# A change to a kernel

A Trainium2 kernel in Tile for eight cores. Each change is traced through the code before it is run; then its result is given, and at the end why.

## The inputs

From the reference program:

~~~python
kernel_name = 'mk_seq_postln_d1_jaxref_r4_12b041'
~~~

The reference program's inputs, by name, type and shape, before any split over the cores:

~~~text
L0_attn_x: bfloat16 [4, 1024, 512]
L0_attn_Wq: bfloat16 [512, 512]
L0_attn_Wk: bfloat16 [512, 32]
L0_attn_Wv: bfloat16 [512, 32]
L0_attn_Wo: bfloat16 [512, 512]
L0_attn_bo: bfloat16 [512]
L0_ffn_gate_w: bfloat16 [512, 1536]
L0_ffn_up_w: bfloat16 [512, 1536]
L0_ffn_down_w: bfloat16 [1536, 512]
L0_ffn_gate_scale: bfloat16 [1536]
L0_ffn_up_scale: bfloat16 [1536]
L0_ffn_down_scale: bfloat16 [512]
~~~

## The kernel

This version passes the check below.

~~~python
from contextlib import ExitStack
import numpy as np
import ml_dtypes
import concourse.bass as bass
import concourse.tile as tile
from concourse import mybir
BF = mybir.dt.bfloat16
F32 = mybir.dt.float32
U16 = mybir.dt.uint16
ALU = mybir.AluOpType
ACT = mybir.ActivationFunctionType
AX = mybir.AxisListType
BIG = -1.0e9
GROUPS = [list(range(8))]
def input_shard_spec():
    return {
        "L0_attn_x": (("core_a", "core_b"), None, None),
        "L0_ffn_gate_w": ("core_a", ("core_b", "hbm")),
        "L0_ffn_up_w": ("core_a", ("core_b", "hbm")),
        "L0_ffn_down_w": (("core_b", "hbm"), "core_a"),
        "L0_ffn_gate_scale": (("core_b", "hbm"),),
        "L0_ffn_up_scale": (("core_b", "hbm"),),
        "L0_ffn_down_scale": ("core_a",),
    }
def _bf(a):
    return np.ascontiguousarray(np.asarray(a, np.float32).astype(ml_dtypes.bfloat16))
def _tables():
    pos = np.arange(-128, 1024).astype(np.float32)
    inv = np.exp(-np.log(np.float32(10000.0)) * (np.arange(0, 16, 2).astype(np.float32) / 16))
    th = pos[None, :] * inv.astype(np.float32)[:, None]
    cos = np.ones((32, 1152), np.float32)
    sin = np.zeros((32, 1152), np.float32)
    cos[0:8] = np.cos(th)
    cos[8:16] = np.cos(th)
    sin[0:8] = -np.sin(th)
    sin[8:16] = np.sin(th)
    cs = np.stack([np.tile(cos, (4, 1)), np.tile(sin, (4, 1))], axis=1)
    swap = np.zeros((128, 128), np.float32)
    for p in range(128):
        d = p % 32
        q = p + 8 if d < 8 else (p - 8 if d < 16 else p)
        swap[q, p] = 1.0
    ident = np.eye(128, dtype=np.float32)
    r = np.arange(32)
    low = np.where(r[:, None] <= r[None, :], BIG, 0.0)
    high = np.where(r[:, None] > r[None, :], BIG, 0.0)
    strips = np.tile(np.concatenate([low.T, high.T], axis=1), (4, 1))
    win0 = np.zeros((2, 128, 160), np.float32)
    for h in range(2):
        for t in range(4):
            w = np.zeros((32, 160), np.float32)
            w[:, 0:32] = low.T
            w[:, 128:160] = high.T
            if h == 0:
                w[:, : 128 - 32 * t] = BIG
            win0[h, 32 * t:32 * t + 32] = w
    mcon = np.zeros((128, 16), np.float32)
    for t in range(4):
        for j in range(16):
            k = 16 * (t % 2) + j
            mcon[32 * t:32 * t + 32, j] = high[k] if t < 2 else low[k]
            if t == 0 and j == 0:
                mcon[0:32, 0] = BIG
    sel = np.zeros((128, 5, 128), np.float32)
    for t in range(4):
        sel[32 * t:32 * t + 16, t, :] = 1.0
        sel[32 * t:32 * t + 16, 4, 32 * t:32 * t + 32] = 1.0
        for k in range(1, 32):
            sel[32 * (k // 16) + 16 + k % 16, t, 96 + k] = 1.0
        for k in range(32):
            sel[64 + 32 * (k // 16) + 16 + k % 16, 4, 32 * t + k] = 1.0
    sel0 = np.stack([sel, sel])
    for t in range(4):
        for c in range(4):
            if c < 3 - t:
                sel0[0, 16, t, 32 * c:32 * c + 32] = 1.0
    sel0[0, 16, 4, :] = 1.0
    blk = np.zeros((128, 4), np.float32)
    for t in range(4):
        blk[32 * t:32 * t + 32, t] = 1.0
    first = np.concatenate([ident, swap, blk], axis=1)
    static = np.concatenate([strips, mcon, sel.reshape(128, -1)], axis=1)
    dyn = np.concatenate([win0, sel0.reshape(2, 128, -1)], axis=2)
    dyn = np.transpose(dyn, (1, 0, 2)).reshape(128, -1)
    return _bf(cs.reshape(128, -1)), _bf(first), _bf(static), _bf(dyn)
def kernel(tc, ins, outs):
    nc = tc.nc
    out = outs[0]
    x = ins["L0_attn_x"]
    cs_np, fi_np, st_np, dy_np = _tables()
    cs_d = nc.inline_tensor(cs_np, name="cs_tab")
    fi_d = nc.inline_tensor(fi_np, name="fi_tab")
    st_d = nc.inline_tensor(st_np, name="st_tab")
    dy_d = nc.inline_tensor(dy_np, name="dy_tab")
    NST = st_np.shape[1]
    NDY = dy_np.shape[1] // 2
    pid = nc.sync.partition_id()
    half = pid % 2
    with (
        tc.sbuf_pool(name="const", bufs=1) as cp,
        tc.sbuf_pool(name="work", bufs=2) as wp,
        tc.psum_pool(name="psS", bufs=3) as psS,
        tc.psum_pool(name="psA", bufs=2) as psA,
        tc.psum_pool(name="psF", bufs=2) as psF,
        tc.psum_pool(name="psY", bufs=1) as psY,
        ExitStack() as stack,
    ):
        nhalf = cp.tile([128, 1], F32, name="nhalf")
        nc.gpsimd.memset(nhalf[:], -0.5)
        warm = cp.tile([128, 1], F32, name="warm")
        nc.gpsimd.memset(warm[:], 1.0)
        warm2 = cp.tile([128, 1], F32, name="warm2")
        nc.gpsimd.tensor_tensor(warm2[:], warm[:], nhalf[:], op=ALU.pow)
        warm3 = cp.tile([128, 1], F32, name="warm3")
        nc.scalar.activation(warm3[:], warm[:], ACT.Exp)
        xs = cp.tile([128, 5, 512], BF, name="xs")
        x0 = x[0]
        fi = cp.tile([128, 260], BF, name="fi")
        nc.scalar.dma_start(out=fi[:], in_=fi_d[:, :])
        wraw = cp.tile([128, 2304], BF, name="wraw")
        nc.scalar.dma_start(out=wraw[:, 0:768].rearrange("p (c i) -> p c i", c=2),
                            in_=ins["L0_ffn_gate_w"].rearrange("(c p) i -> p c i", p=128))
        nc.scalar.dma_start(out=wraw[:, 768:1536].rearrange("p (c i) -> p c i", c=2),
                            in_=ins["L0_ffn_up_w"].rearrange("(c p) i -> p c i", p=128))
        scl = cp.tile([128, 1024], BF, name="scl")
        nc.scalar.dma_start(out=scl[:, 0:384], in_=ins["L0_ffn_gate_scale"][:].partition_broadcast(128))
        nc.scalar.dma_start(out=scl[:, 384:768], in_=ins["L0_ffn_up_scale"][:].partition_broadcast(128))
        nc.sync.dma_start(out=xs[:, 0, :], in_=x0[bass.ds(half * 384, 128), :])
        for k in range(2):
            nc.sync.dma_start(
                out=xs[:, 1 + 2 * k:3 + 2 * k, :],
                in_=x0[bass.ds(half * 512 + 256 * k, 256), :].rearrange("(n p) c -> p n c", p=128))
        wk = cp.tile([128, 4, 32], BF, name="wk")
        nc.sync.dma_start(out=wk[:], in_=ins["L0_attn_Wk"].rearrange("(c p) o -> p c o", p=128))
        wq = cp.tile([128, 4, 512], BF, name="wq")
        nc.sync.dma_start(out=wq[:], in_=ins["L0_attn_Wq"].rearrange("(c p) o -> p c o", p=128))
        cs = cp.tile([128, 2, 640], BF, name="cs")
        nc.sync.dma_start(out=cs[:], in_=cs_d[:, :].rearrange("p (a t) -> p a t", a=2)[:, :, bass.ds(half * 512, 640)])
        dy = cp.tile([128, NDY], BF, name="dy")
        nc.sync.dma_start(out=dy[:], in_=dy_d[:, bass.ds(half * NDY, NDY)])
        st = cp.tile([128, NST], BF, name="st")
        nc.sync.dma_start(out=st[:], in_=st_d[:, :])
        nc.sync.dma_start(out=wraw[:, 1536:2304].rearrange("p (c i) -> p c i", c=3),
                          in_=ins["L0_ffn_down_w"].rearrange("(c p) i -> p c i", p=128))
        nc.sync.dma_start(out=scl[:, 768:1024], in_=ins["L0_ffn_down_scale"][:].partition_broadcast(128))
        wv = cp.tile([128, 4, 32], BF, name="wv")
        nc.sync.dma_start(out=wv[:], in_=ins["L0_attn_Wv"].rearrange("(c p) o -> p c o", p=128))
        wo = cp.tile([128, 4, 512], BF, name="wo")
        nc.sync.dma_start(out=wo[:], in_=ins["L0_attn_Wo"].rearrange("(c p) o -> p c o", p=128))
        bo = cp.tile([128, 512], BF, name="bo")
        nc.sync.dma_start(out=bo[:], in_=ins["L0_attn_bo"][:].partition_broadcast(128))
        ident, swap, blkb = fi[:, 0:128], fi[:, 128:256], fi[:, 256:260]
        strips = st[:, 0:64].rearrange("p (a k) -> p a k", a=2)
        mcon = st[:, 64:80]
        sel = st[:, 80:720].rearrange("p (s k) -> p s k", s=5)
        win0 = dy[:, 0:160]
        sel0 = dy[:, 160:800].rearrange("p (s k) -> p s k", s=5)
        blk = cp.tile([128, 4], F32, name="blk")
        nc.vector.tensor_copy(blk[:], blkb)
        every = cp.tile([128, 4, 8, 512], BF, name="every")
        wgu = cp.tile([128, 8, 1536], BF, name="wgu")
        wdn = cp.tile([128, 8, 768], BF, name="wdn")
        cc = stack.enter_context(tc.collective(replica_groups=GROUPS, shared_outs=[wgu[:], wdn[:], every[:]], sems=6))
        xT = cp.tile([128, 4, 640], BF, name="xT")
        def xpose(n):
            pt = psA.tile([128, 4, 128], BF, name="pt", tag="A")
            for c in range(4):
                nc.tensor.transpose(pt[:, c, :], xs[:, n, c * 128:(c + 1) * 128], ident)
            (nc.vector.tensor_copy if n % 2 else nc.scalar.copy)(xT[:, :, n * 128:(n + 1) * 128], pt[:])
        def rope(dst, src_ps, cosv, sinv, shape):
            n = int(np.prod(shape))
            v = (lambda a: a) if len(shape) == 1 else (lambda a: a.rearrange("p (g t) -> p g t", g=shape[0]))
            raw = wp.tile([128, n], BF, name=f"raw{n}")
            nc.scalar.copy(raw[:], src_ps)
            rp = psY.tile([128, 512], F32, name="rp", tag="Y")
            nc.tensor.matmul(rp[:, 0:n], lhsT=swap, rhs=raw[:], start=True, stop=True)
            t1 = wp.tile([128, n], BF, name=f"t1{n}")
            nc.vector.tensor_tensor(v(t1[:]), v(raw[:]), cosv, op=ALU.mult)
            t2 = wp.tile([128, n], BF, name=f"t2{n}")
            nc.vector.tensor_tensor(v(t2[:]), v(rp[:, 0:n]), sinv, op=ALU.mult)
            nc.vector.tensor_tensor(dst, v(t1[:]), v(t2[:]), op=ALU.add)
        wk4 = cp.tile([128, 4, 4, 32], BF, name="wk4")
        kT = cp.tile([128, 640], BF, name="kT")
        kTz = cp.tile([128, 4, 640], BF, name="kTz")
        qT = cp.tile([128, 4, 4, 128], BF, name="qT")
        va = cp.tile([128, 17, 33], BF, name="va")
        vb = cp.tile([128, 4, 4, 33], BF, name="vb")
        def kproj(a, n):
            kp = psF.tile([128, 512], F32, name="kp", tag="F")
            for c in range(4):
                nc.tensor.matmul(kp[:, 0:n], lhsT=wk4[:, c].rearrange("p a b -> p (a b)"),
                                 rhs=xT[:, c, a:a + n], start=(c == 0), stop=(c == 3))
            rope(kT[:, a:a + n], kp[:, 0:n], cs[:, 0, a:a + n], cs[:, 1, a:a + n], (n,))
            for h in range(4):
                nc.scalar.activation(kTz[:, h, a:a + n], kT[:, a:a + n], ACT.Copy, scale=blk[:, h:h + 1])
        def qproj(b):
            qp = psF.tile([128, 4, 128], F32, name="qp", tag="F")
            s = slice(128 + 128 * b, 256 + 128 * b)
            for g in range(4):
                for c in range(4):
                    nc.tensor.matmul(qp[:, g, :], lhsT=wq[:, c, g * 128:(g + 1) * 128], rhs=xT[:, c, s],
                                     start=(c == 0), stop=(c == 3), skip_group_check=True)
            bc = lambda a: a.unsqueeze(1).to_broadcast([128, 4, 128])
            rope(qT[:, b], qp[:].rearrange("p g t -> p (g t)"), bc(cs[:, 0, s]), bc(cs[:, 1, s]), (4, 128))
        def vproj(w0, w1):
            vp = psF.tile([128, 9, 32], F32, name="vp", tag="F")
            for w in range(w0, w1):
                for c in range(4):
                    nc.tensor.matmul(vp[:, w - w0, :], lhsT=xT[:, c, 32 * w:32 * w + 128], rhs=wv[:, c, :],
                                     start=(c == 0), stop=(c == 3), skip_group_check=True)
            nc.scalar.copy(va[:, w0:w1, 0:32], vp[:, 0:w1 - w0, :])
        wexp = cp.tile([128, 2304], BF, name="wexp")
        wsum = cp.tile([128, 2304], F32, name="wsum")
        wmag = cp.tile([128, 2304], BF, name="wmag")
        wrnd = cp.tile([128, 2304], BF, name="wrnd")
        wmine = cp.tile([128, 2304], BF, name="wmine")
        def quantize(a, n):
            s = slice(a, a + n)
            nc.vector.tensor_scalar(wexp[:, s].bitcast(U16), wraw[:, s].bitcast(U16), 0x7F80, None, op0=ALU.bitwise_and)
            nc.vector.tensor_scalar(wmag[:, s], wexp[:, s], 2.0 ** -6, 1.5 * 2.0 ** 20, op0=ALU.max, op1=ALU.mult)
            nc.gpsimd.tensor_tensor(wsum[:, s], wraw[:, s], wmag[:, s], op=ALU.add)
            nc.gpsimd.tensor_tensor(wrnd[:, s], wsum[:, s], wmag[:, s], op=ALU.subtract)
        def scale(a, n, sc, c, eng):
            v = lambda t: t[:, a:a + n].rearrange("p (c i) -> p c i", c=c)
            eng.tensor_tensor(v(wmine), v(wrnd), sc.unsqueeze(1).to_broadcast([128, c, n // c]), op=ALU.mult)
        def send_weights(k):
            a, n, dst = ((0, 1536, wgu), (1536, 768, wdn))[k]
            i = cc.remote_dma_broadcast_einops(dst[:], wmine[:, a:a + n], remote_sem=cc.sems[k], repeat="R p f -> S p R f")
            cc.wait_inc(cc.sems[k], i, acquire=[dst[:]])
        nc.vector.tensor_copy(wk4[:], wk[:].unsqueeze(2).to_broadcast([128, 4, 4, 32]))
        xpose(0)
        xpose(1)
        quantize(0, 768)
        quantize(768, 768)
        kproj(0, 256)
        qproj(0)
        for n in range(2, 5):
            xpose(n)
        nc.vector.tensor_scalar(scl[:, 384:768], scl[:, 384:768], 0.5, None, op0=ALU.mult)
        scale(0, 768, scl[:, 0:384], 2, nc.vector)
        scale(768, 768, scl[:, 384:768], 2, nc.vector)
        send_weights(0)
        quantize(1536, 768)
        scale(1536, 768, scl[:, 768:1024], 3, nc.gpsimd)
        send_weights(1)
        mpads = []
        for i in range(2):
            mp = cp.tile([128, 16, 32], BF, name=f"mp{i}")
            nc.gpsimd.memset(mp[:, :, 0:16], 0.0)
            nc.gpsimd.tensor_copy(mp[:, :, 16:32], mcon.unsqueeze(1).to_broadcast([128, 16, 16]))
            mpads.append(mp)
        xb = cp.tile([128, 4, 512], BF, name="xb")
        wgv = wgu[:].rearrange("p s (m c i) -> p s m c i", m=2, c=2)
        wdv = wdn[:].rearrange("p s (c i) -> p s c i", c=3)
        OT = cp.tile([128, 4, 4, 128], BF, name="OT")
        x1T = cp.tile([128, 4, 512], BF, name="x1T")
        x1 = cp.tile([128, 4, 512], BF, name="x1")
        hT = cp.tile([128, 12, 512], BF, name="hT")
        Ds = {}
        def attn_max(b):
            mp = mpads[b % 2]
            mpf = mp[:].rearrange("p h s -> p (h s)")
            for i0 in range(0, 16, 3):
                nh = min(3, 16 - i0)
                S = psS.tile([128, 512], F32, name="S", tag="S")
                Sv = S[:, 0:160 * nh].rearrange("p (h k) -> p h k", h=nh)
                if b == 0:
                    nc.tensor.matmul(Sv, lhsT=ident, rhs=win0.unsqueeze(1).to_broadcast([128, nh, 160]),
                                     start=True, stop=False, skip_group_check=True)
                else:
                    nc.tensor.matmul(
                        S[:, 0:160 * nh].rearrange("p (h a k) -> p h a k", h=nh, k=32)[:, :, 0:5:4, :], lhsT=ident,
                        rhs=strips.unsqueeze(1).to_broadcast([128, nh, 2, 32]),
                        start=True, stop=False, skip_group_check=True)
                for i in range(i0, i0 + nh):
                    g, h = i // 4, i % 4
                    for t in range(4):
                        w0 = 128 * b + 32 * t
                        nc.tensor.matmul(Sv[32 * t:32 * t + 32, i - i0, :], lhsT=qT[:, b, g, 32 * t:32 * t + 32],
                                         rhs=kTz[:, h, w0:w0 + 160], start=False, stop=(i == i0 + nh - 1),
                                         tile_position=(0, 32 * t), skip_group_check=True)
                nc.vector.tensor_reduce(mpf[:, 33 * i0:33 * (i0 + nh - 1) + 1:33], Sv, axis=AX.X, op=ALU.max, negate=True)
            D = wp.tile([128, 16, 32], BF, name="D")
            nc.vector.transpose(D[:].rearrange("p h q -> p (h q)"), mpf)
            Ds[b] = D
        def attn_out(b):
            Df = Ds[b][:].rearrange("p h q -> p (h q)")
            pm = wp.tile([128, 5, 512], BF, name="pm")
            sl = sel0 if b == 0 else sel
            for u in (4, 0, 1, 2, 3):
                T = psS.tile([128, 512], F32, name="T", tag="S")
                Tv = T[:].rearrange("p (g h q) -> p g h q", g=4, h=4)
                nc.tensor.matmul(T[:], lhsT=sl[:, u, :], rhs=Df, start=True, stop=False, skip_group_check=True)
                for h in range(4):
                    if u < 4:
                        w0 = 128 * b + 32 * u
                        nc.tensor.matmul(Tv[:, :, h, :], lhsT=kTz[:, h, w0 + 32:w0 + 160],
                                         rhs=qT[:, b, :, 32 * u:32 * u + 32], start=False, stop=(h == 3),
                                         skip_group_check=True)
                    else:
                        for t in range(4):
                            w0 = 128 * b + 32 * t
                            nc.tensor.matmul(Tv[32 * t:32 * t + 32, :, h, :], lhsT=kTz[:, h, w0:w0 + 32],
                                             rhs=qT[:, b, :, 32 * t:32 * t + 32], start=False, stop=(h == 3),
                                             tile_position=(0, 32 * t), skip_group_check=True)
                nc.scalar.activation(pm[:, u, :], T[:], ACT.Exp, scale=32.0 ** -0.5)
            for tp in range(2):
                ov = psA.tile([128, 8, 33], F32, name="ov", tag="A")
                for t2 in range(2):
                    t = 2 * tp + t2
                    for g in range(4):
                        nc.tensor.matmul(ov[:, 4 * t2 + g, :], lhsT=pm[:, t, 128 * g:128 * g + 128],
                                         rhs=va[:, 4 * b + t + 1, :], start=True, stop=False, skip_group_check=True)
                        nc.tensor.matmul(ov[:, 4 * t2 + g, :], lhsT=pm[:, 4, 128 * g:128 * g + 128],
                                         rhs=vb[:, b, t, :], start=False, stop=True, skip_group_check=True)
                rz = wp.tile([128, 8, 1], F32, name="rz")
                nc.vector.reciprocal(rz[:], ov[:, :, 32:33])
                on = wp.tile([128, 4, 2, 32], BF, name="on")
                nc.vector.tensor_tensor(on[:].rearrange("p g t d -> p t g d"),
                                        ov[:, :, 0:32].rearrange("p (t g) d -> p t g d", t=2),
                                        rz[:].rearrange("p (t g) o -> p t g o", t=2).to_broadcast([128, 2, 4, 32]),
                                        op=ALU.mult)
                nc.vector.transpose(OT[:, b, :, 64 * tp:64 * tp + 64], on[:].rearrange("p g t d -> p g (t d)"))
        def layernorm(src_ps, dst, on_act):
            stt = wp.tile([128, 6], F32, name="stt")
            nc.vector.bn_stats(stt[:], src_ps)
            mv = wp.tile([128, 2], F32, name="mv")
            nc.vector.bn_aggr(mv[:], stt[:])
            ve = wp.tile([128, 1], F32, name="ve")
            nc.gpsimd.tensor_scalar(ve[:], mv[:, 1:2], 1e-5, None, op0=ALU.add)
            rs = wp.tile([128, 1], F32, name="rs")
            nc.gpsimd.tensor_tensor(rs[:], ve[:], nhalf[:], op=ALU.pow)
            if on_act:
                nb = wp.tile([128, 1], F32, name="nb")
                nc.gpsimd.tensor_scalar(nb[:], mv[:, 0:1], rs[:], -1.0, op0=ALU.mult, op1=ALU.mult)
                nc.scalar.activation(dst, src_ps, ACT.Identity, bias=nb[:], scale=rs[:])
            else:
                nc.vector.tensor_scalar(dst, src_ps, mv[:, 0:1], rs[:], op0=ALU.subtract, op1=ALU.mult)
        def outproj(b):
            yp = psA.tile([128, 512], F32, name="yp", tag="A")
            nc.tensor.matmul(yp[:], lhsT=ident, rhs=xb[:, b, :], start=True, stop=False)
            for g in range(4):
                nc.tensor.matmul(yp[:], lhsT=OT[:, b, g, :], rhs=wo[:, g, :],
                                 start=False, stop=(g == 3))
            layernorm(yp[:], x1[:, b, :], True)
            pt = psA.tile([128, 4, 128], BF, name="pt2", tag="A")
            for c in range(4):
                nc.tensor.transpose(pt[:, c, :], x1[:, b, c * 128:(c + 1) * 128], ident)
            nc.scalar.copy(x1T[:, :, b * 128:(b + 1) * 128], pt[:])
        def ffn(b):
            N = slice(128 * b, 128 * b + 128)
            for ip in range(6):
                fp = psF.tile([128, 2, 2, 128], F32, name="fp", tag="F")
                for m in range(2):
                    for i2 in range(2):
                        it = 2 * ip + i2
                        for c in range(4):
                            s = (c // 2) * 4 + it // 3
                            i0 = (it % 3) * 128
                            nc.tensor.matmul(fp[:, m, i2, :], lhsT=wgv[:, s, m, c % 2, i0:i0 + 128], rhs=x1T[:, c, N],
                                             start=(c == 0), stop=(c == 3), skip_group_check=True)
                th = wp.tile([128, 2, 128], F32, name="th")
                nc.scalar.activation(th[:], fp[:, 0], ACT.Tanh, scale=0.5)
                uu = wp.tile([128, 2, 128], BF, name="uu")
                nc.scalar.copy(uu[:], fp[:, 1])
                gg = wp.tile([128, 2, 128], BF, name="gg")
                nc.vector.scalar_tensor_tensor(gg[:], th[:], 1.0, fp[:, 0], op0=ALU.add, op1=ALU.mult)
                nc.vector.tensor_tensor(hT[:, 2 * ip:2 * ip + 2, N], gg[:], uu[:], op=ALU.mult)
            yp = psY.tile([128, 512], F32, name="y2p", tag="Y")
            for it in range(12):
                nc.tensor.matmul(yp[:].rearrange("p (a o) -> p a o", a=2), lhsT=hT[:, it, N],
                                 rhs=wdv[:, it // 3::4, it % 3, :],
                                 start=(it == 0), stop=(it == 11))
                if it == 7:
                    nc.tensor.matmul(yp[:], lhsT=ident, rhs=x1[:, b, :], start=False, stop=False)
            ob = wp.tile([128, 512], BF, name="ob")
            layernorm(yp[:], ob[:], False)
            i = cc.remote_dma_broadcast_einops(every[:, b], ob[:], remote_sem=cc.sems[2 + b], repeat="R p f -> S p R f")
            cc.wait_inc(cc.sems[2 + b], i, acquire=[every[:, b]])
            (nc.sync if b % 2 else nc.scalar).dma_start(
                out=out[:, :, :].rearrange("n s f -> (n s) f").rearrange("(r b p) f -> b p r f", r=8, b=4)[b], in_=every[:, b])
        nc.gpsimd.memset(va[:, :, 32:33], 1.0)
        attn_max(0)
        kproj(256, 384)
        qproj(1)
        vproj(0, 9)
        for t in range(4):
            nc.vector.tensor_scalar(vb[:, 0:2, t, :], va[:, 0:8:4, :], blk[:, t:t + 1], None, op0=ALU.mult)
        attn_max(1)
        for b in range(4):
            nc.gpsimd.tensor_tensor(xb[:, b, :], xs[:, 1 + b, :], bo[:], op=ALU.add)
        attn_out(0)
        outproj(0)
        qproj(2)
        vproj(9, 17)
        for t in range(4):
            nc.vector.tensor_scalar(vb[:, 2:4, t, :], va[:, 8:16:4, :], blk[:, t:t + 1], None, op0=ALU.mult)
        qproj(3)
        attn_max(2)
        attn_out(1)
        outproj(1)
        attn_max(3)
        attn_out(2)
        outproj(2)
        attn_out(3)
        outproj(3)
        for b in range(4):
            ffn(b)
~~~

## The check

Each version is built for the chip and then run in the instruction-level simulator with its race detector on. The run must end, and the outputs must be finite and agree with the reference within bounds. A version can fail by a data race, a semaphore race, a deadlock, NaN or inf, wrong values, a read of memory that it has not written, or a refusal by the build. The simulator fills memory that was never written with NaN and refuses most reads of bytes that still belong to an earlier tile. Tile gives a tile its slot at its first write; tiles of one tag take their slots in the order in which the code first writes them, while other ready work may be reordered; a deadlock over slots is found when the kernel is built.

## Change 1, to the kernel above

~~~diff
--- before.py
+++ after.py
@@ -54,45 +54,20 @@
             if h == 0:
                 w[:, : 128 - 32 * t] = BIG
             win0[h, 32 * t:32 * t + 32] = w
-    mcon = np.zeros((128, 16), np.float32)
-    for t in range(4):
-        for j in range(16):
-            k = 16 * (t % 2) + j
-            mcon[32 * t:32 * t + 32, j] = high[k] if t < 2 else low[k]
-            if t == 0 and j == 0:
-                mcon[0:32, 0] = BIG
-    sel = np.zeros((128, 5, 128), np.float32)
-    for t in range(4):
-        sel[32 * t:32 * t + 16, t, :] = 1.0
-        sel[32 * t:32 * t + 16, 4, 32 * t:32 * t + 32] = 1.0
-        for k in range(1, 32):
-            sel[32 * (k // 16) + 16 + k % 16, t, 96 + k] = 1.0
-        for k in range(32):
-            sel[64 + 32 * (k // 16) + 16 + k % 16, 4, 32 * t + k] = 1.0
-    sel0 = np.stack([sel, sel])
-    for t in range(4):
-        for c in range(4):
-            if c < 3 - t:
-                sel0[0, 16, t, 32 * c:32 * c + 32] = 1.0
-    sel0[0, 16, 4, :] = 1.0
     blk = np.zeros((128, 4), np.float32)
     for t in range(4):
         blk[32 * t:32 * t + 32, t] = 1.0
-    first = np.concatenate([ident, swap, blk], axis=1)
-    static = np.concatenate([strips, mcon, sel.reshape(128, -1)], axis=1)
-    dyn = np.concatenate([win0, sel0.reshape(2, 128, -1)], axis=2)
-    dyn = np.transpose(dyn, (1, 0, 2)).reshape(128, -1)
-    return _bf(cs.reshape(128, -1)), _bf(first), _bf(static), _bf(dyn)
+    first = np.concatenate([ident, swap, blk, strips], axis=1)
+    dyn = np.transpose(win0, (1, 0, 2)).reshape(128, -1)
+    return _bf(cs.reshape(128, -1)), _bf(first), _bf(dyn)
 def kernel(tc, ins, outs):
     nc = tc.nc
     out = outs[0]
     x = ins["L0_attn_x"]
-    cs_np, fi_np, st_np, dy_np = _tables()
+    cs_np, fi_np, dy_np = _tables()
     cs_d = nc.inline_tensor(cs_np, name="cs_tab")
     fi_d = nc.inline_tensor(fi_np, name="fi_tab")
-    st_d = nc.inline_tensor(st_np, name="st_tab")
     dy_d = nc.inline_tensor(dy_np, name="dy_tab")
-    NST = st_np.shape[1]
     NDY = dy_np.shape[1] // 2
     pid = nc.sync.partition_id()
     half = pid % 2
@@ -113,9 +88,14 @@
         nc.gpsimd.tensor_tensor(warm2[:], warm[:], nhalf[:], op=ALU.pow)
         warm3 = cp.tile([128, 1], F32, name="warm3")
         nc.scalar.activation(warm3[:], warm[:], ACT.Exp)
+        zero = cp.tile([128, 512], BF, name="zero")
+        nc.vector.memset(zero[:], 0.0)
+        zp = psY.tile([128, 512], F32, name="zp", tag="Y")
+        for i in range(9):
+            nc.tensor.matmul(zp[:], lhsT=zero[:, 0:128], rhs=zero[:], start=True, stop=True)
         xs = cp.tile([128, 5, 512], BF, name="xs")
         x0 = x[0]
-        fi = cp.tile([128, 260], BF, name="fi")
+        fi = cp.tile([128, 324], BF, name="fi")
         nc.scalar.dma_start(out=fi[:], in_=fi_d[:, :])
         wraw = cp.tile([128, 2304], BF, name="wraw")
         nc.scalar.dma_start(out=wraw[:, 0:768].rearrange("p (c i) -> p c i", c=2),
@@ -138,8 +118,6 @@
         nc.sync.dma_start(out=cs[:], in_=cs_d[:, :].rearrange("p (a t) -> p a t", a=2)[:, :, bass.ds(half * 512, 640)])
         dy = cp.tile([128, NDY], BF, name="dy")
         nc.sync.dma_start(out=dy[:], in_=dy_d[:, bass.ds(half * NDY, NDY)])
-        st = cp.tile([128, NST], BF, name="st")
-        nc.sync.dma_start(out=st[:], in_=st_d[:, :])
         nc.sync.dma_start(out=wraw[:, 1536:2304].rearrange("p (c i) -> p c i", c=3),
                           in_=ins["L0_ffn_down_w"].rearrange("(c p) i -> p c i", p=128))
         nc.sync.dma_start(out=scl[:, 768:1024], in_=ins["L0_ffn_down_scale"][:].partition_broadcast(128))
@@ -150,11 +128,8 @@
         bo = cp.tile([128, 512], BF, name="bo")
         nc.sync.dma_start(out=bo[:], in_=ins["L0_attn_bo"][:].partition_broadcast(128))
         ident, swap, blkb = fi[:, 0:128], fi[:, 128:256], fi[:, 256:260]
-        strips = st[:, 0:64].rearrange("p (a k) -> p a k", a=2)
-        mcon = st[:, 64:80]
-        sel = st[:, 80:720].rearrange("p (s k) -> p s k", s=5)
-        win0 = dy[:, 0:160]
-        sel0 = dy[:, 160:800].rearrange("p (s k) -> p s k", s=5)
+        strips = fi[:, 260:324].rearrange("p (a k) -> p a k", a=2)
+        win0 = dy[:]
         blk = cp.tile([128, 4], F32, name="blk")
         nc.vector.tensor_copy(blk[:], blkb)
         every = cp.tile([128, 4, 8, 512], BF, name="every")
@@ -167,11 +142,11 @@
             for c in range(4):
                 nc.tensor.transpose(pt[:, c, :], xs[:, n, c * 128:(c + 1) * 128], ident)
             (nc.vector.tensor_copy if n % 2 else nc.scalar.copy)(xT[:, :, n * 128:(n + 1) * 128], pt[:])
-        def rope(dst, src_ps, cosv, sinv, shape):
+        def rope(dst, src_ps, cosv, sinv, shape, scale):
             n = int(np.prod(shape))
             v = (lambda a: a) if len(shape) == 1 else (lambda a: a.rearrange("p (g t) -> p g t", g=shape[0]))
             raw = wp.tile([128, n], BF, name=f"raw{n}")
-            nc.scalar.copy(raw[:], src_ps)
+            nc.scalar.activation(raw[:], src_ps, ACT.Copy, scale=scale)
             rp = psY.tile([128, 512], F32, name="rp", tag="Y")
             nc.tensor.matmul(rp[:, 0:n], lhsT=swap, rhs=raw[:], start=True, stop=True)
             t1 = wp.tile([128, n], BF, name=f"t1{n}")
@@ -190,7 +165,7 @@
             for c in range(4):
                 nc.tensor.matmul(kp[:, 0:n], lhsT=wk4[:, c].rearrange("p a b -> p (a b)"),
                                  rhs=xT[:, c, a:a + n], start=(c == 0), stop=(c == 3))
-            rope(kT[:, a:a + n], kp[:, 0:n], cs[:, 0, a:a + n], cs[:, 1, a:a + n], (n,))
+            rope(kT[:, a:a + n], kp[:, 0:n], cs[:, 0, a:a + n], cs[:, 1, a:a + n], (n,), 1.0)
             for h in range(4):
                 nc.scalar.activation(kTz[:, h, a:a + n], kT[:, a:a + n], ACT.Copy, scale=blk[:, h:h + 1])
         def qproj(b):
@@ -201,7 +176,7 @@
                     nc.tensor.matmul(qp[:, g, :], lhsT=wq[:, c, g * 128:(g + 1) * 128], rhs=xT[:, c, s],
                                      start=(c == 0), stop=(c == 3), skip_group_check=True)
             bc = lambda a: a.unsqueeze(1).to_broadcast([128, 4, 128])
-            rope(qT[:, b], qp[:].rearrange("p g t -> p (g t)"), bc(cs[:, 0, s]), bc(cs[:, 1, s]), (4, 128))
+            rope(qT[:, b], qp[:].rearrange("p g t -> p (g t)"), bc(cs[:, 0, s]), bc(cs[:, 1, s]), (4, 128), 32.0 ** -0.5)
         def vproj(w0, w1):
             vp = psF.tile([128, 9, 32], F32, name="vp", tag="F")
             for w in range(w0, w1):
@@ -209,20 +184,18 @@
                     nc.tensor.matmul(vp[:, w - w0, :], lhsT=xT[:, c, 32 * w:32 * w + 128], rhs=wv[:, c, :],
                                      start=(c == 0), stop=(c == 3), skip_group_check=True)
             nc.scalar.copy(va[:, w0:w1, 0:32], vp[:, 0:w1 - w0, :])
-        wexp = cp.tile([128, 2304], BF, name="wexp")
         wsum = cp.tile([128, 2304], F32, name="wsum")
         wmag = cp.tile([128, 2304], BF, name="wmag")
-        wrnd = cp.tile([128, 2304], BF, name="wrnd")
         wmine = cp.tile([128, 2304], BF, name="wmine")
         def quantize(a, n):
             s = slice(a, a + n)
-            nc.vector.tensor_scalar(wexp[:, s].bitcast(U16), wraw[:, s].bitcast(U16), 0x7F80, None, op0=ALU.bitwise_and)
-            nc.vector.tensor_scalar(wmag[:, s], wexp[:, s], 2.0 ** -6, 1.5 * 2.0 ** 20, op0=ALU.max, op1=ALU.mult)
+            nc.vector.tensor_scalar(wmag[:, s].bitcast(U16), wraw[:, s].bitcast(U16), 0x7F80, None, op0=ALU.bitwise_and)
+            nc.vector.tensor_scalar(wmag[:, s], wmag[:, s], 2.0 ** -6, 1.5 * 2.0 ** 20, op0=ALU.max, op1=ALU.mult)
             nc.gpsimd.tensor_tensor(wsum[:, s], wraw[:, s], wmag[:, s], op=ALU.add)
-            nc.gpsimd.tensor_tensor(wrnd[:, s], wsum[:, s], wmag[:, s], op=ALU.subtract)
+            nc.gpsimd.tensor_tensor(wraw[:, s], wsum[:, s], wmag[:, s], op=ALU.subtract)
         def scale(a, n, sc, c, eng):
             v = lambda t: t[:, a:a + n].rearrange("p (c i) -> p c i", c=c)
-            eng.tensor_tensor(v(wmine), v(wrnd), sc.unsqueeze(1).to_broadcast([128, c, n // c]), op=ALU.mult)
+            eng.tensor_tensor(v(wmine), v(wraw), sc.unsqueeze(1).to_broadcast([128, c, n // c]), op=ALU.mult)
         def send_weights(k):
             a, n, dst = ((0, 1536, wgu), (1536, 768, wdn))[k]
             i = cc.remote_dma_broadcast_einops(dst[:], wmine[:, a:a + n], remote_sem=cc.sems[k], repeat="R p f -> S p R f")
@@ -243,12 +216,6 @@
         quantize(1536, 768)
         scale(1536, 768, scl[:, 768:1024], 3, nc.gpsimd)
         send_weights(1)
-        mpads = []
-        for i in range(2):
-            mp = cp.tile([128, 16, 32], BF, name=f"mp{i}")
-            nc.gpsimd.memset(mp[:, :, 0:16], 0.0)
-            nc.gpsimd.tensor_copy(mp[:, :, 16:32], mcon.unsqueeze(1).to_broadcast([128, 16, 16]))
-            mpads.append(mp)
         xb = cp.tile([128, 4, 512], BF, name="xb")
         wgv = wgu[:].rearrange("p s (m c i) -> p s m c i", m=2, c=2)
         wdv = wdn[:].rearrange("p s (c i) -> p s c i", c=3)
@@ -256,22 +223,24 @@
         x1T = cp.tile([128, 4, 512], BF, name="x1T")
         x1 = cp.tile([128, 4, 512], BF, name="x1")
         hT = cp.tile([128, 12, 512], BF, name="hT")
-        Ds = {}
-        def attn_max(b):
-            mp = mpads[b % 2]
-            mpf = mp[:].rearrange("p h s -> p (h s)")
-            for i0 in range(0, 16, 3):
-                nh = min(3, 16 - i0)
+        Ps = {}
+        UNITS = ((0, 3), (3, 3), (6, 3), (9, 3), (12, 2), (14, 2))
+        def attn_scores(b):
+            nm = wp.tile([128, 16], F32, name="nm")
+            P = wp.tile([128, 16, 160], BF, name="P")
+            for i0, nh in UNITS:
                 S = psS.tile([128, 512], F32, name="S", tag="S")
                 Sv = S[:, 0:160 * nh].rearrange("p (h k) -> p h k", h=nh)
-                if b == 0:
-                    nc.tensor.matmul(Sv, lhsT=ident, rhs=win0.unsqueeze(1).to_broadcast([128, nh, 160]),
-                                     start=True, stop=False, skip_group_check=True)
-                else:
-                    nc.tensor.matmul(
-                        S[:, 0:160 * nh].rearrange("p (h a k) -> p h a k", h=nh, k=32)[:, :, 0:5:4, :], lhsT=ident,
-                        rhs=strips.unsqueeze(1).to_broadcast([128, nh, 2, 32]),
-                        start=True, stop=False, skip_group_check=True)
+                for t in range(4):
+                    r = slice(32 * t, 32 * t + 32)
+                    if b == 0:
+                        nc.tensor.matmul(Sv[r], lhsT=ident[:, r], rhs=win0.unsqueeze(1).to_broadcast([128, nh, 160]),
+                                         start=True, stop=False, tile_position=(0, 32 * t), skip_group_check=True)
+                    else:
+                        nc.tensor.matmul(
+                            S[r, 0:160 * nh].rearrange("p (h a k) -> p h a k", h=nh, k=32)[:, :, 0:5:4, :],
+                            lhsT=ident[:, r], rhs=strips.unsqueeze(1).to_broadcast([128, nh, 2, 32]),
+                            start=True, stop=False, tile_position=(0, 32 * t), skip_group_check=True)
                 for i in range(i0, i0 + nh):
                     g, h = i // 4, i % 4
                     for t in range(4):
@@ -279,39 +248,29 @@
                         nc.tensor.matmul(Sv[32 * t:32 * t + 32, i - i0, :], lhsT=qT[:, b, g, 32 * t:32 * t + 32],
                                          rhs=kTz[:, h, w0:w0 + 160], start=False, stop=(i == i0 + nh - 1),
                                          tile_position=(0, 32 * t), skip_group_check=True)
-                nc.vector.tensor_reduce(mpf[:, 33 * i0:33 * (i0 + nh - 1) + 1:33], Sv, axis=AX.X, op=ALU.max, negate=True)
-            D = wp.tile([128, 16, 32], BF, name="D")
-            nc.vector.transpose(D[:].rearrange("p h q -> p (h q)"), mpf)
-            Ds[b] = D
+                nc.vector.tensor_reduce(nm[:, i0:i0 + nh], Sv, axis=AX.X, op=ALU.max, negate=True)
+                for i in range(i0, i0 + nh):
+                    nc.scalar.activation(P[:, i, :], Sv[:, i - i0, :], ACT.Exp, bias=nm[:, i:i + 1])
+            Ps[b] = P
         def attn_out(b):
-            Df = Ds[b][:].rearrange("p h q -> p (h q)")
-            pm = wp.tile([128, 5, 512], BF, name="pm")
-            sl = sel0 if b == 0 else sel
-            for u in (4, 0, 1, 2, 3):
-                T = psS.tile([128, 512], F32, name="T", tag="S")
-                Tv = T[:].rearrange("p (g h q) -> p g h q", g=4, h=4)
-                nc.tensor.matmul(T[:], lhsT=sl[:, u, :], rhs=Df, start=True, stop=False, skip_group_check=True)
-                for h in range(4):
-                    if u < 4:
-                        w0 = 128 * b + 32 * u
-                        nc.tensor.matmul(Tv[:, :, h, :], lhsT=kTz[:, h, w0 + 32:w0 + 160],
-                                         rhs=qT[:, b, :, 32 * u:32 * u + 32], start=False, stop=(h == 3),
-                                         skip_group_check=True)
-                    else:
-                        for t in range(4):
-                            w0 = 128 * b + 32 * t
-                            nc.tensor.matmul(Tv[32 * t:32 * t + 32, :, h, :], lhsT=kTz[:, h, w0:w0 + 32],
-                                             rhs=qT[:, b, :, 32 * t:32 * t + 32], start=False, stop=(h == 3),
-                                             tile_position=(0, 32 * t), skip_group_check=True)
-                nc.scalar.activation(pm[:, u, :], T[:], ACT.Exp, scale=32.0 ** -0.5)
+            P = Ps[b]
+            pm = wp.tile([128, 4, 16, 32], BF, name="pm")
+            pl = wp.tile([128, 16, 32], BF, name="pl")
+            for i0, nh in UNITS:
+                pt = psA.tile([128, 3, 128], BF, name="ptp", tag="A")
+                for i in range(i0, i0 + nh):
+                    nc.tensor.transpose(pt[:, i - i0, :], P[:, i, 32:160], ident)
+                nc.scalar.copy(pm[:, :, i0:i0 + nh, :].rearrange("p t h q -> p h t q"),
+                               pt[:, 0:nh, :].rearrange("p h (t q) -> p h t q", t=4))
+            nc.vector.transpose(pl[:], P[:, :, 0:32])
             for tp in range(2):
                 ov = psA.tile([128, 8, 33], F32, name="ov", tag="A")
                 for t2 in range(2):
                     t = 2 * tp + t2
                     for g in range(4):
-                        nc.tensor.matmul(ov[:, 4 * t2 + g, :], lhsT=pm[:, t, 128 * g:128 * g + 128],
+                        nc.tensor.matmul(ov[:, 4 * t2 + g, :], lhsT=pm[:, t, 4 * g:4 * g + 4, :].rearrange("p h q -> p (h q)"),
                                          rhs=va[:, 4 * b + t + 1, :], start=True, stop=False, skip_group_check=True)
-                        nc.tensor.matmul(ov[:, 4 * t2 + g, :], lhsT=pm[:, 4, 128 * g:128 * g + 128],
+                        nc.tensor.matmul(ov[:, 4 * t2 + g, :], lhsT=pl[:, 4 * g:4 * g + 4, :].rearrange("p h q -> p (h q)"),
                                          rhs=vb[:, b, t, :], start=False, stop=True, skip_group_check=True)
                 rz = wp.tile([128, 8, 1], F32, name="rz")
                 nc.vector.reciprocal(rz[:], ov[:, :, 32:33])
@@ -380,13 +339,13 @@
             (nc.sync if b % 2 else nc.scalar).dma_start(
                 out=out[:, :, :].rearrange("n s f -> (n s) f").rearrange("(r b p) f -> b p r f", r=8, b=4)[b], in_=every[:, b])
         nc.gpsimd.memset(va[:, :, 32:33], 1.0)
-        attn_max(0)
+        attn_scores(0)
         kproj(256, 384)
         qproj(1)
         vproj(0, 9)
         for t in range(4):
             nc.vector.tensor_scalar(vb[:, 0:2, t, :], va[:, 0:8:4, :], blk[:, t:t + 1], None, op0=ALU.mult)
-        attn_max(1)
+        attn_scores(1)
         for b in range(4):
             nc.gpsimd.tensor_tensor(xb[:, b, :], xs[:, 1 + b, :], bo[:], op=ALU.add)
         attn_out(0)
@@ -396,10 +355,10 @@
         for t in range(4):
             nc.vector.tensor_scalar(vb[:, 2:4, t, :], va[:, 8:16:4, :], blk[:, t:t + 1], None, op0=ALU.mult)
         qproj(3)
-        attn_max(2)
+        attn_scores(2)
         attn_out(1)
         outproj(1)
-        attn_max(3)
+        attn_scores(3)
         attn_out(2)
         outproj(2)
         attn_out(3)
~~~

### Trace

1. Hunks in order.
 - `_tables`: `mcon`, `sel`, `sel0` go. `strips` joins `first`; `dyn` is only `win0`; three tables are returned.
 - Setup: the `st` tile and its DMA go. `zero` and `zp` (psY tag "Y") come with nine matmuls. `fi` becomes 324 wide.
 - `rope` takes `scale`: 1.0 for K, `32.0 ** -0.5` for Q.
 - `quantize` works in place in `wmag` and `wraw`; `wexp` and `wrnd` go.
 - `mpads`, `Ds` and `D` go. `attn_scores` adds `nm`, `P`, column-tiled mask matmuls and an Exp per head.
 - `attn_out` transposes `P` on TensorE into `ptp` (psA tag "A"), copies to `pm`, and uses a Vector transpose for `pl`.
 - Calls are renamed.

2. Table widths. `first` holds 128 + 128 + 4 + 64 = 324 columns, equal to the tile `[128, 324]`; `strips = fi[:, 260:324]` takes the last 64. `win0` [2,128,160] is transposed to [128,2,160] and flattened to 320, so NDY = 160, and `bass.ds(half * NDY, NDY)` picks the right half. Nothing printed still names `st`, `mcon`, `sel` or `sel0`.

3. Warm-up matmuls. `nc.vector.memset(zero[:], 0.0)` writes all 512 columns before `lhsT=zero[:, 0:128], rhs=zero[:]`. The output is 512 fp32, one bank. All nine use start=True and are on one engine, and the Trainium skill's TensorE page has matmuls complete in program order. Does the unread `zp` block psY, with its single buffer? Its only accessors are these matmuls, so its release depends on them alone; the next "Y" tile, `rp` of `kproj(0, 256)`, then takes the slot. No cycle.

4. `rope`. The parameter `scale` shadows the function `scale` only inside `rope`. Both callers pass six arguments. `raw` for Q is scaled before the rotation; rotation is linear, so `qT` carries 1/sqrt(32). The Exp has lost its own scale, so the factor is applied exactly once. ScalarE computes func(scale * in + bias), so Copy with an immediate scale is legal.

5. `quantize` in place. The U16 AND writes `wmag[:, s]`, then max/mult reads and writes exactly the same range in bf16. Overlap is total, not shifted, so a two-port split reads each element before its own write. GpSimd reads `wraw` and `wmag` into `wsum`, then writes `wraw[:, s]` from `wsum` and `wmag`. Does anything need the old `wraw`? The AND and the add come earlier in code and are tracked as readers; only `scale` reads afterwards, through `v(wraw)`. The slices 0:768, 768:1536 and 1536:2304 are disjoint. The values equal the former `wrnd`.

6. Mask matmuls. For t = 2, `lhsT=ident[:, 64:96]` has K = 128, M = 32; the output is rows 64:96, each equal to `rhs` row 64+m. `tile_position=(0, 64)` agrees with output partition 64 and operand partition 0. For b = 0, N = 160·3 = 480 ≤ 512; for b > 0, N = 64·nh = 192 or 128, and output [32,nh,2,32] matches `rhs`. The row tile is always 0, so only column tiles share the bank; the Trainium skill's PSUM page allows different column tiles into one bank on disjoint partitions.

7. Accumulation bits. Each start=True matmul of 32 rows clears the bank's bits on its own quadrant only. Does t = 1 wipe the mask of t = 0? No, the zero region is bank × written quadrants. All four precede the score matmuls. Afterwards, for b > 0, columns 0:32 and 128:160 of each head have bits set and accumulate the score; columns 32:128 are clear and are overwritten. Each head's 160 columns are written once in each quadrant with start=False. For b = 0 all columns are set and all accumulate. In both cases every S element read has been written.

8. Units: (0,3),(3,3),(6,3),(9,3),(12,2),(14,2) cover heads 0..15. First trip: `nm[:, 0:3]`, then three Exps into P[:, 0..2, :]. Middle trip i0 = 6 writes nm 6:9. Last trip: nm 14:16, P[:, 14..15, :]. Each Exp reads `nm[:, i:i+1]`, an F32 [128,1] pointer operand, written by the preceding reduce. VectorE and ScalarE both read the bank of S, but the Exp depends on the reduce through `nm`, and Tile serializes same-bank accesses besides.

9. Could a row be wholly masked or overflow? In the first half, t = 0, `w[:, :128] = BIG` leaves columns 128:160 with `high.T`; q = 0 sees k = 0. Each query sees itself. The max is therefore a real score, the exponent is at most 0, and masked entries near -1e9 give 0. The denominator is at least about one.

10. Layout of `pm`. P row 32t+q, column j of 32:160, is key 128b+32t+32+j. The transpose gives partition j, column (t q). The copy puts it in `pm[j, t, i, q]`; both views are [128, nh, 4, 32]. With t = 3, b = 1 the partner is `va[:, 8, :]`, i.e. V at 256 + j, and the key is 128+96+32+j = 256+j. They agree. `lhsT=pm[:, t, 4g:4g+4, :]` is contiguous, 128 columns ordered (h q), as before.

11. Layout of `pl`. The 32×32 block transpose turns P[32t+q, i, k] into pl[32t+k, i, q]. `vb[:, b, t, :]` is `va[:, 4b, :]` kept only on quadrant t, so row 32t+k is key 128b+32t+k, the low block's key. The input walks 16 runs of 32 with step 160 along the partition; dim 0 carries all partitions. The kernel already passes `nc.vector.transpose` a stepped 3-D output for OT, but a stepped input is new here; the Trainium skill does not say whether it is allowed. The shapes [128,16,32] match and every inner run is one block.

12. TensorE transposes: bf16 in, bf16 out, 128 elements per run starting at multiples of 256 bytes, so pairs are aligned words. The `ptp` tile is 768 bytes, within one bank. The copy reads only `0:nh`, which were written. PSUM banks: 3 + 2 + 2 + 1 = 8, unchanged.

13. Slots. `P` has two: scores(0) and scores(1) fill them; attn_out(0) ends P0 before scores(2) writes; attn_out(1) ends P1 before scores(3). "A" order: six `ptp`, each freed by its ScalarE copy, then two `ov`, `yp`, `pt2`; none waits on a later one. The S tiles are freed by their Exps, with three slots.

14. Space. Added: zero 1024, fi 128, nm about 256 padded, P 10240, pl 2048. Removed: wexp and wrnd 9216, st 1440, dy 1280, mp 2048, D 2048, pm 2048. The total falls.

15. Weighing. No race, unwritten read or wrong index was found. The riskiest new access is the stepped-input `nc.vector.transpose(pl[:], P[:, :, 0:32])`; its index map closes against `vb[:, 0:2, t, :], va[:, 0:8:4, :], blk[:, t:t + 1]`. The residue is a builder rule on that operand. The forecast is a pass.

Verdict before the run: it passes the check (chance of passing: 88 in 100).

### Result

The version passed the check.

## Why change 1 passed

A near version was refused by the build:

~~~text
ValueError: Not enough space for pool "work" with 41 kb per partition, max_allocated=0 in MemoryType.SB. There was 40.8125 kb per partition left
Pool allocated at kernel.py:91
~~~

From that version to this one:

~~~diff
--- before.py
+++ after.py
@@ -185,18 +185,16 @@
                                      start=(c == 0), stop=(c == 3), skip_group_check=True)
             nc.scalar.copy(va[:, w0:w1, 0:32], vp[:, 0:w1 - w0, :])
-        wexp = cp.tile([128, 2304], BF, name="wexp")
         wsum = cp.tile([128, 2304], F32, name="wsum")
         wmag = cp.tile([128, 2304], BF, name="wmag")
-        wrnd = cp.tile([128, 2304], BF, name="wrnd")
         wmine = cp.tile([128, 2304], BF, name="wmine")
         def quantize(a, n):
             s = slice(a, a + n)
-            nc.vector.tensor_scalar(wexp[:, s].bitcast(U16), wraw[:, s].bitcast(U16), 0x7F80, None, op0=ALU.bitwise_and)
-            nc.vector.tensor_scalar(wmag[:, s], wexp[:, s], 2.0 ** -6, 1.5 * 2.0 ** 20, op0=ALU.max, op1=ALU.mult)
+            nc.vector.tensor_scalar(wmag[:, s].bitcast(U16), wraw[:, s].bitcast(U16), 0x7F80, None, op0=ALU.bitwise_and)
+            nc.vector.tensor_scalar(wmag[:, s], wmag[:, s], 2.0 ** -6, 1.5 * 2.0 ** 20, op0=ALU.max, op1=ALU.mult)
             nc.gpsimd.tensor_tensor(wsum[:, s], wraw[:, s], wmag[:, s], op=ALU.add)
-            nc.gpsimd.tensor_tensor(wrnd[:, s], wsum[:, s], wmag[:, s], op=ALU.subtract)
+            nc.gpsimd.tensor_tensor(wraw[:, s], wsum[:, s], wmag[:, s], op=ALU.subtract)
         def scale(a, n, sc, c, eng):
             v = lambda t: t[:, a:a + n].rearrange("p (c i) -> p c i", c=c)
-            eng.tensor_tensor(v(wmine), v(wrnd), sc.unsqueeze(1).to_broadcast([128, c, n // c]), op=ALU.mult)
+            eng.tensor_tensor(v(wmine), v(wraw), sc.unsqueeze(1).to_broadcast([128, c, n // c]), op=ALU.mult)
         def send_weights(k):
             a, n, dst = ((0, 1536, wgu), (1536, 768, wdn))[k]
~~~

The tight place is SBUF. `P` takes 5120 bytes in each of two buffers. By the printed tiles `work` needs 2 × 20992 = 41984 bytes, exactly the message's 41 kb, with the five tiles under 32 bytes (`stt`, `mv`, `ve`, `rs`, `nb`) rounded up to 32 bytes each. The original kernel's `work` came to 33664 bytes by the same count, so the change adds 8320. The dropped tables and `mp` tiles, less `zero` and the wider `fi`, give back only 3616.

The near version kept `wexp` and `wrnd`, each 2304 bf16 values or 4608 bytes. It had 40.8125 kb left and was short by 192 bytes. The builder's rule, from the message, is that a pool must fit in what the earlier pools leave. Dropping both tiles frees 9216 bytes, which leaves 49.8125 kb for 41.

Reuse stays right because the AND and the add read the original `wraw` before `nc.gpsimd.tensor_tensor(wraw[:, s], wsum[:, s], wmag[:, s], op=ALU.subtract)` overwrites it. That subtract takes its inputs from `wsum` and `wmag`, and Tile orders accesses to a tile. The max/mult on `wmag` reads and writes the same range, with no shift.

The trace in hindsight. The forecast was right. Step 14 decided the space question, because it counted "wexp and wrnd 9216" among the removals. Step 5 showed that the reuse of `wmag` and `wraw` keeps the values.

Step 14 is false in "nm about 256 padded". `nm` is 16 fp32 values, 64 bytes, and two buffers make 128; the message's 41 kb fits only that. The total still falls, by 4512 bytes.

Step 11 left open whether `nc.vector.transpose` takes a stepped input, and step 15 carried that doubt. The pass settles it for the builder and simulator; a chip was not run. No step rested on left-out lines.

To carry over. When a change adds large double-buffered tiles, add up in bytes what each pool gains and loses. Where a scratch tile is folded into its source to make room, check that every read of the old contents precedes the overwrite.
